# A change to a kernel

A Trainium2 kernel in raw Bass. Each change is traced through the code before it is run; then its result is given, and at the end why.

## The kernel

This version passes the check below. Parts that the changes do not touch are left out, as marked.

~~~python
import math
from contextlib import ExitStack
import numpy as np
import concourse.bass as bass
from concourse import mybir
def build_decoder(nc, t):
    F32 = mybir.dt.float32
    BF16 = mybir.dt.bfloat16
    I32 = mybir.dt.int32
    ALU = mybir.AluOpType
    ACT = mybir.ActivationFunctionType
    X = mybir.AxisListType.X
    ds = bass.ds
    P = 128
    S, BATCH, D = t["x"].shape
    NC = BATCH // P
    TOK = S * BATCH
    HEADS, DH = 16, D // 16
    CTX = t["ctx_1024"].shape[1]
    M = t["L0_xattn_projection"].shape[0]
    E, _, I = t["L0_ffn_rt_gate"].shape
    HALVES = I // P
    PAIRS = S * (S + 1) // 2 - 1
    PB = [0, 0, 2, 5]
    EPS_LN, EPS_X = 1e-5, 1e-6
    INV_SQRT_D = 1.0 / math.sqrt(D)
    INV_SQRT_DH = 1.0 / math.sqrt(DH)
# ... lines 28 to 30 left out
    AT_SCORE, AT_BASE, AT_TOKEN = D, D + 1, 2 * D + 1
    RW = 2 * D + 2
# ... lines 33 to 39 left out
    with ctx:
        def sb(name, shape, dt=F32):
            return ctx.enter_context(nc.sbuf_tensor(name, shape, dt))
        def sem(name):
            return ctx.enter_context(nc.semaphore(name))
        table = nc.dram_tensor("slot_table", (FILLER + P, RW), F32, kind="Internal").ap()
        ident = sb("ident", [P, P])
        before = sb("before", [P, P], BF16)
        ones16 = sb("ones16", [P, P], BF16)
        rev = sb("rev", [P, E])
        region = sb("region", [P, E])
# ... lines 51 to 57 stand in the diff
        w_t = sb("w_t", [P, 4 * P])
        bias = sb("bias", [P, 4 * P])
        beta = sb("beta", [P, HEADS])
        qscale = sb("qscale", [P, HEADS])
        proj = sb("proj", [M, D])
        proj_t = sb("proj_t", [D, M])
        ctx1 = sb("ctx1", [CTX, S * (D + 1)])
        ctx_t = sb("ctx_t", [D, S * CTX])
        rf_k = sb("rf_k", [CTX, S * M])
        kvz = sb("kvz", [M, S * (D + 1)])
        gate = sb("gate", [D, E])
        sh_gu = sb("sh_gu", [D, 2 * I])
        sh_dn = sb("sh_dn", [P, HALVES * D])
# ... lines 71 to 79 stand in the diff
        SW = (S - 1) * S * HEADS
        score = sb("score", [P, NC * SW])
        smax = sb("smax", [P, NC * (S - 1) * HEADS])
        ssub = sb("ssub", [P, NC * SW])
        prob = sb("prob", [P, NC * SW])
        ssum = sb("ssum", [P, NC * (S - 1) * HEADS])
# ... lines 86 to 92 stand in the diff
        ve = sb("ve", [P, NC * 2 * S])
        rs = sb("rs", [P, NC * 2 * S])
        x1 = sb("x1", [P, NC * CW])
        x1_t = sb("x1_t", [P, CW])
        rf_q = sb("rf_q", [M, CW])
        den = sb("den", [P, NC * S])
        rden = sb("rden", [P, NC * S])
        rows = sb("rows", [P, NC * S * RW])
        x2_t = sb("x2_t", [P, NC * CW])
        sg = sb("sg", [P, HALVES * CW])
        hid = sb("hid", [P, 2 * HALVES * CW])
# ... lines 104 to 107 left out
        hot = sb("hot", [P, NC * S * E], BF16)
        cum = sb("cum", [P, (NC * S + 1) * E], BF16)
        tsc = sb("tsc", [P, NC * S])
        rk = sb("rk", [P, NC * S * E])
        rkh = sb("rkh", [P, NC * S * E])
        pos = sb("pos", [P, NC * S], I32)
        cnt = sb("cnt", [1, E])
# ... lines 115 to 139 left out
        bank = [ctx.enter_context(nc.psum_tensor(f"bank{i}", [P, 512], F32)) for i in range(8)]
        ld_w, ld_bias, ld_beta, ld_ctx, ld_proj, ld_gate = map(
# ... lines 142 to 158 stand in the diff
            sem, ["r2_sb", "st2_sb", "mv2_sb", "ve2_sb", "rs2_sb", "x2_sb", "x2t_ps", "x2t_sb"])
        lg_ps, ltop_sb, leq_sb, lcand_sb, lfirst_sb, hot_sb, cum_sb, tsc_sb, sc_sb, rank_ps, rk_sb, rkh_sb, pos_sb = map(
            sem, ["lg_ps", "ltop_sb", "leq_sb", "lcand_sb", "lfirst_sb", "hot_sb", "cum_sb", "tsc_sb", "sc_sb",
                  "rank_ps", "rk_sb", "rkh_sb", "pos_sb"])
        scat, fill = sem("scat"), sem("fill")
        g_ps, sg_sb, hid_sb, sy_ps, rowb_sb = map(sem, ["g_ps", "sg_sb", "hid_sb", "sy_ps", "rowb_sb"])
# ... lines 165 to 172 left out
        def tile_of(buf, c, s, w=D, row=None):
            row = w if row is None else row
            return buf[:, ds((c * S + s) * row, w)]
        def chunk_of(buf, c, w):
            return buf[:, ds(c * w, w)]
        def rows_part(c, at, w):
            return rows[:, c * S * RW:(c + 1) * S * RW].rearrange("p (s w) -> p s w", s=S)[:, :, at:at + w]
        def qkv_part(c, s, part, n=1):
            v = qkv[:, ds((c * S + s) * 3 * D, n * 3 * D)].rearrange("p (j w) -> p j w", w=3 * D)
            return v[:, :, part * D:(part + 1) * D]
        def pair_products(engine, c, i):
            return engine.tensor_tensor(pq[:, PB[i] * D:(PB[i] + i + 1) * D].rearrange("p (j d) -> p j d", d=D),
                                        qkv_part(c, 0, 1, i + 1), qkv_part(c, i, 0).to_broadcast([P, i + 1, D]), ALU.mult)
        block = ctx.enter_context(nc.Block())
# ... lines 187 to 196 stand in the diff
                         t["L0_ffn_sh_down"].rearrange("(h p) d -> p h d", p=P)).then_inc(ld_sh, 16)
            gu = rt_gu[:].rearrange("p (e i) -> p e i", e=E)
            sp.dma_start(gu[:, :, 0:I], t["L0_ffn_rt_gate"].rearrange("e h i -> h e i")).then_inc(ld_rt, 16)
            sp.dma_start(gu[:, :, I:2 * I], t["L0_ffn_rt_up"].rearrange("e h i -> h e i")).then_inc(ld_rt, 16)
# ... lines 201 to 231 left out
        def _(g):
# ... lines 233 to 237 left out
            g.affine_select(out=before[:], in_=ones16[:], compare_op=ALU.is_gt, fill=0.0, base=0,
                            pattern=[[1, P]], channel_multiplier=-1).then_inc(k_mask, 1)
            g.memset(ctx1[:].rearrange("p (s w) -> p s w", s=S)[:, :, D:D + 1], 1.0)
            g.memset(score[:], -1e30)
            g.memset(upto[:], 1.0)
# ... lines 243 to 249 stand in the diff
                g.iota(col.bitcast(I32), pattern=[[BATCH, S], [1, 1]], base=c * P, channel_multiplier=1)
# ... lines 251 to 253 left out
            g.iota(bcol[:], pattern=[[1, NBP]], base=0, channel_multiplier=0, allow_small_or_imprecise_dtypes=True
                   ).then_inc(k_const, 1)
# ... lines 256 to 279 stand in the diff
                    at = c * S + s
                    if at:
                        g.wait_ge(cum_sb, at)
                    g.tensor_tensor(cum[:, (at + 1) * E:(at + 2) * E], cum[:, at * E:(at + 1) * E],
                                    hot[:, at * E:(at + 1) * E], ALU.add).then_inc(cum_sb, 1)
            def score_of(c):
                g.wait_ge(tsc_sb, c + 1)
                g.tensor_scalar(rows_part(c, AT_SCORE, 1), chunk_of(tsc, c, S).unsqueeze(2), 0.5, 0.5, ALU.mult, ALU.add).then_inc(sc_sb, 1)
            def scatter(c):
                g.wait_ge(pos_sb, c + 1)
                g.wait_ge(sc_sb, c + 1)
                g.wait_ge(rowb_sb, c + 1)
                for s in range(S):
                    g.indirect_dma_start(
# ... lines 294 to 312 stand in the diff
                g.wait_ge(ve3_sb, b + 1)
                g.tensor_tensor(rs3[:, r:r + 1], ve3[:, r:r + 1], mhalf[:, 0:1], ALU.pow).then_inc(rs3_sb, 1)
# ... lines 315 to 329 left out
                send(b % RING)
# ... lines 331 to 363 stand in the diff
            def shared_silu(c, h):
# ... lines 365 to 392 stand in the diff
                a.wait_ge(xst_ps, b + 1)
                a.copy(xs_t[:, q * D:(q + 1) * D], bank[q][:, 0:D]).then_inc(xst_sb, 1)
            def silu(b, q, r):
                a.wait_ge(gu_ps, b + 1)
                a.activation(si[:, q * I:(q + 1) * I], bank[2 + q][:, 0:I], ACT.Silu,
                             scale=slots[:, r * RW + AT_SCORE:r * RW + AT_SCORE + 1]).then_inc(si_sb, 1)
# ... lines 399 to 414 left out
                step(b, b % RING, NB - 1 - b)
# ... lines 416 to 436 stand in the diff
                    v.wait_ge(score_sb, 3 * c)
                pair_products(v, c, S - 1).then_inc(pq3_sb, 1)
            def scores(c):
                for i in range(1, S):
                    if i < S - 1:
                        v.wait_ge(pq_sb, 2 * c + i)
                    else:
                        v.wait_ge(pq3_sb, c + 1)
                    at = c * SW + (i - 1) * S * HEADS
                    v.tensor_reduce(score[:, at:at + (i + 1) * HEADS],
                                    pq[:, PB[i] * D:(PB[i] + i + 1) * D].rearrange("p (g d) -> p g d", d=DH),
                                    X, ALU.add).then_inc(score_sb, 1)
# ... lines 449 to 453 left out
            def softmax_max(c):
                v.wait_ge(score_sb, 3 * c + 3)
                v.tensor_reduce(chunk_of(smax, c, SQ), by_query(chunk_of(score, c, SW)), X, ALU.max).then_inc(smax_sb, 1)
            def softmax_sub(c):
                v.wait_ge(smax_sb, c + 1)
                v.tensor_tensor(by_query(chunk_of(ssub, c, SW)), by_query(chunk_of(score, c, SW)),
                                over_keys(chunk_of(smax, c, SQ)), ALU.subtract).then_inc(ssub_sb, 1)
            def softmax_sum(c):
                v.wait_ge(exp_sb, c + 1)
                v.tensor_reduce(chunk_of(ssum, c, SQ), by_query(chunk_of(prob, c, SW)), X, ALU.add).then_inc(ssum_sb, 1)
                v.wait_ge(ssum_sb, c + 1)
                v.reciprocal(chunk_of(srec, c, SQ), chunk_of(ssum, c, SQ)).then_inc(srec_sb, 1)
                v.wait_ge(srec_sb, c + 1)
                v.tensor_tensor(by_query(chunk_of(prob, c, SW)), by_query(chunk_of(prob, c, SW)),
                                over_keys(chunk_of(srec, c, SQ)), ALU.mult).then_inc(prob_sb, 1)
            def attend(c):
                v.wait_ge(prob_sb, c + 1)
                if c:
                    v.wait_ge(att_ps, c)
                for i in range(1, S):
                    n = (i + 1) * HEADS
                    at = c * SW + (i - 1) * S * HEADS
                    p = prob[:, at:at + n].rearrange("p (j h) -> p j h", h=HEADS)
                    v.tensor_tensor(
# ... lines 478 to 525 stand in the diff
                v.wait_ge(ltop_sb, c + 1)
                v.tensor_tensor(by_tile(chunk_of(leq, c, W)), lg, over_e(chunk_of(ltop, c, S)), ALU.is_equal).then_inc(leq_sb, 1)
                v.wait_ge(leq_sb, c + 1)
                v.tensor_tensor(by_tile(chunk_of(lcand, c, W)), by_tile(chunk_of(leq, c, W)),
# ... lines 530 to 533 left out
                v.tensor_tensor(by_tile(chunk_of(hot, c, W)), by_tile(chunk_of(lcand, c, W)),
                                over_e(chunk_of(lfirst, c, S)), ALU.is_equal).then_inc(hot_sb, 1)
            def place(c):
# ... lines 537 to 543 stand in the diff
                v.wait_ge(rkh_sb, c + 1)
                with nc.allow_low_precision(reason="row numbers are whole and under 2**24: exact in float32"):
                    v.tensor_reduce(chunk_of(pos, c, S), by_tile(chunk_of(rkh, c, W)), X, ALU.add).then_inc(pos_sb, 1)
            def shared_hidden(c, h):
# ... lines 548 to 550 left out
                at = ((c % 2) * HALVES + h) * CW
                v.tensor_tensor(hid[:, at:at + CW], sg[:, h * CW:(h + 1) * CW], bank[2 * h + 1][:], ALU.mult
                                ).then_inc(hid_sb, 1)
# ... lines 554 to 607 stand in the diff
                ins.then_inc(tab, 1)
                v.wait_ge(tab, step[0])
            for h in range(HALVES):
# ... lines 611 to 617 stand in the diff
            tabled(v.tensor_reduce(nblk[:], g3, X, ALU.add))
            m3 = nmask[:].rearrange("p (e f) -> p e f", e=E)
            tabled(v.tensor_tensor(m3, upto[:].rearrange("p (e f) -> p e f", e=E),
                                   nblk[:].unsqueeze(1).to_broadcast([1, E, E]), ALU.mult))
# ... lines 622 to 685 left out
        @block.tensor
# ... lines 687 to 719 stand in the diff
                for i in range(1, S):
                    pe.wait_ge(pv_sb, 3 * c + i)
                    for j in range(i + 1):
                        at = (PB[i] + j) * D
                        last = pe.matmul(bank[0][:, i * D:(i + 1) * D], pv[:, at:at + D], ident[:],
                                         start=j == 0, stop=j == i)
                last.then_inc(att_ps, 1)
# ... lines 727 to 849 stand in the diff
                    shared_up(c + 1)
                shared_down(c)
# ... lines 852 to 928 left out
~~~

## The check

Each version is built for the chip and then run in the instruction-level simulator with its race detector on. The run must end, and the outputs must be finite and agree with the reference within bounds. A version can fail by a data race, a semaphore race, a deadlock, NaN or inf, wrong values, a read of memory that it has not written, or a refusal by the build. The simulator fills memory that was never written with NaN and refuses most reads of bytes that still belong to an earlier tile. The race detector takes semaphore waits and drains, with what follows from them, as order. Queue order serves between TensorE's matmuls and transposes, except in the row-tile case below; on another engine it does not order a compute instruction's write after an earlier compute instruction's read, whatever the distance. It also counts as data races, when nothing orders them, two engines on one PSUM bank and 32-partition quadrant, reads included; two matmuls from different row tiles of one tiling mode into one bank and quadrant; and two Pool instructions in which different Q7 cores both read or both write the same 16 partitions, the cores being counted from each operand's start partition. A wait on an engine's compute instruction covers its earlier compute instructions. Most reads of SBUF or PSUM bytes last written under another tensor's name are refused, padding included.

## Change 1, to the kernel above

~~~diff
--- before.py
+++ after.py
@@ -51,7 +51,9 @@
         kcol = sb("kcol", [1, KB])
         bcol = sb("bcol", [1, NBP])
         upto = sb("upto", [1, E * E])
-        eps_ln = sb("eps_ln", [P, 1])
+        spread = sb("spread", [65, P], BF16)
+        bias3 = sb("bias3", [65, 4 * P], BF16)
+        brest = sb("brest", [65, 4 * P])
         mhalf = sb("mhalf", [P, S])
         filler = sb("filler", [P, RW])
         w_nat = sb("w_nat", [P, 4 * P])
@@ -71,9 +73,7 @@
         rt_gu = sb("rt_gu", [D, E * 2 * I])
         rt_dn = sb("rt_dn", [P, E * HALVES * D])
         CW = S * D
-        HW = CW // 2
         x0 = sb("x0", [P, NC * CW])
-        xb = sb("xb", [P, NC * CW])
         x0_t = sb("x0_t", [P, NC * CW])
         qkv = sb("qkv", [P, NC * S * 3 * D])
         pq = sb("pq", [P, PAIRS * D])
@@ -86,7 +86,6 @@
         srec = sb("srec", [P, NC * (S - 1) * HEADS])
         pv = sb("pv", [P, PAIRS * D])
         att_t = sb("att_t", [P, CW])
-        r1 = sb("r1", [P, CW])
         r2 = sb("r2", [P, CW])
         st = sb("st", [P, NC * 2 * S * 6])
         mv = sb("mv", [P, NC * 2 * S * 2])
@@ -142,17 +141,17 @@
             sem, ["ld_w", "ld_bias", "ld_beta", "ld_ctx", "ld_proj", "ld_gate"])
         ld_x = [sem(f"ld_x{c}") for c in range(NC)]
         ld_sh, ld_rt = sem("ld_sh"), sem("ld_rt")
-        k_zero, k_mask, k_const, k_cum0 = sem("k_zero"), sem("k_mask"), sem("k_const"), sem("k_cum0")
-        w_ps, w_sb, qs_sb, bq_sb, c_ps, c_sb, fk_ps, fk_sb, kv_ps, kv_sb = map(
-            sem, ["w_ps", "w_sb", "qs_sb", "bq_sb", "c_ps", "c_sb", "fk_ps", "fk_sb", "kv_ps", "kv_sb"])
-        x0t_ps, x0t_sb, qkv_ps, qkv_sb, pq_sb, xb_sb = map(
-            sem, ["x0t_ps", "x0t_sb", "qkv_ps", "qkv_sb", "pq_sb", "xb_sb"])
+        k_zero, k_mask, k_spread, k_const = sem("k_zero"), sem("k_mask"), sem("k_spread"), sem("k_const")
+        w_ps, w_sb, qs_sb, b3_sb, c_ps, c_sb, fk_ps, fk_sb, kv_ps, kv_sb = map(
+            sem, ["w_ps", "w_sb", "qs_sb", "b3_sb", "c_ps", "c_sb", "fk_ps", "fk_sb", "kv_ps", "kv_sb"])
+        x0t_ps, x0t_sb, qkv_ps, qkv_sb, pq_sb = map(
+            sem, ["x0t_ps", "x0t_sb", "qkv_ps", "qkv_sb", "pq_sb"])
         score_sb, smax_sb, ssub_sb, exp_sb, ssum_sb, srec_sb, prob_sb, pv_sb = map(
             sem, ["score_sb", "smax_sb", "ssub_sb", "exp_sb", "ssum_sb", "srec_sb", "prob_sb", "pv_sb"])
         att_ps, att_t_sb, ao_ps = map(sem, ["att_ps", "att_t_sb", "ao_ps"])
         pq3_sb = sem("pq3_sb")
-        r1_sb, st1_sb, mv1_sb, ve1_sb, rs1_sb, x1_sb = map(
-            sem, ["r1_sb", "st1_sb", "mv1_sb", "ve1_sb", "rs1_sb", "x1_sb"])
+        st1_sb, mv1_sb, ve1_sb, rs1_sb, x1_sb = map(
+            sem, ["st1_sb", "mv1_sb", "ve1_sb", "rs1_sb", "x1_sb"])
         x1t_ps, x1t_sb, fq_ps, fq_sb, xo_ps, den_sb, rden_sb = map(
             sem, ["x1t_ps", "x1t_sb", "fq_ps", "fq_sb", "xo_ps", "den_sb", "rden_sb"])
         r2_sb, st2_sb, mv2_sb, ve2_sb, rs2_sb, x2_sb, x2t_ps, x2t_sb = map(
@@ -187,10 +186,13 @@
         @block.sync
         def _(sp):
             sp.dma_start(x0[:, 0:CW].rearrange("p (s d) -> p s d", s=S), x_in[0]).then_inc(ld_x[0], 16)
-            for n, w in enumerate(("Wq", "Wk", "Wv", "Wo")):
+            for n, w in ((2, "Wv"), (3, "Wo")):
                 sp.dma_start(w_nat[:, n * P:(n + 1) * P], t[f"L0_attn_{w}"]).then_inc(ld_w, 16)
+            for n, w in ((0, "bq"), (1, "bk")):
+                sp.dma_start(bias[:, n * D:(n + 1) * D], t[f"L0_attn_{w}"].unsqueeze(0).to_broadcast([P, D])).then_inc(ld_bias, 16)
             for c in range(1, NC):
                 sp.dma_start(x0[:, c * CW:(c + 1) * CW].rearrange("p (s d) -> p s d", s=S), x_in[c]).then_inc(ld_x[c], 16)
+            sp.dma_start(gate[:], t["L0_ffn_gate_w"]).then_inc(ld_gate, 16)
             sp.dma_start(sh_gu[:, 0:I], t["L0_ffn_sh_gate"]).then_inc(ld_sh, 16)
             sp.dma_start(sh_gu[:, I:2 * I], t["L0_ffn_sh_up"]).then_inc(ld_sh, 16)
             sp.dma_start(sh_dn[:].rearrange("p (h d) -> p h d", h=HALVES),
@@ -243,7 +245,6 @@
             g.memset(filler[:, 0:AT_TOKEN], 0.0)
             g.memset(filler[:, AT_TOKEN:RW].bitcast(I32), NOTOK)
             g.memset(mhalf[:], -0.5)
-            g.memset(eps_ln[:], EPS_LN)
             g.memset(cum[:, 0:E], 0.0)
             for c in range(NC):
                 col = rows_part(c, AT_TOKEN, 1)
@@ -256,24 +257,19 @@
             g.wait_ge(k_const, 1)
             g.affine_select(out=upto[:], in_=upto[:], compare_op=ALU.is_ge, fill=0.0, base=0,
                             pattern=[[1, E], [-1, E]], channel_multiplier=0).then_inc(k_const, 1)
-            def residual_bias(c):
-                g.wait_ge(ld_x[c], 16)
-                bo = bias[:, 3 * D:4 * D].unsqueeze(1).to_broadcast([P, S, D])
-                g.tensor_tensor(chunk_of(xb, c, CW).rearrange("p (s d) -> p s d", s=S),
-                                chunk_of(x0, c, CW).rearrange("p (s d) -> p s d", s=S), bo, ALU.add).then_inc(xb_sb, 1)
             def products(c):
                 if c:
                     g.wait_ge(score_sb, 3 * c)
                 for i in range(1, S - 1):
                     g.wait_ge(qkv_sb, S * c + i + 1)
                     pair_products(g, c, i).then_inc(pq_sb, 1)
-            def rstd(n, c, h, mv_ready, ve_done, rs_done):
-                g.wait_ge(mv_ready, S * c + 2 * h + 2)
-                at = (c * 2 + n) * S + 2 * h
-                var = mv[:, at * 2:(at + 2) * 2].rearrange("p (s w) -> p s w", w=2)[:, :, 1:2]
-                g.tensor_scalar(ve[:, at:at + 2], var, EPS_LN, None, ALU.add).then_inc(ve_done, 1)
-                g.wait_ge(ve_done, 2 * c + h + 1)
-                g.tensor_tensor(rs[:, at:at + 2], ve[:, at:at + 2], mhalf[:, 0:2], ALU.pow).then_inc(rs_done, 1)
+            def rstd(n, c, mv_ready, ve_done, rs_done):
+                g.wait_ge(mv_ready, S * c + S)
+                at = (c * 2 + n) * S
+                var = mv[:, at * 2:(at + S) * 2].rearrange("p (s w) -> p s w", w=2)[:, :, 1:2]
+                g.tensor_scalar(ve[:, at:at + S], var, EPS_LN, None, ALU.add).then_inc(ve_done, 1)
+                g.wait_ge(ve_done, c + 1)
+                g.tensor_tensor(rs[:, at:at + S], ve[:, at:at + S], mhalf[:], ALU.pow).then_inc(rs_done, 1)
             def count(c):
                 g.wait_ge(hot_sb, c + 1)
                 for s in range(S):
@@ -294,19 +290,17 @@
                         out=table[:, :],
                         out_offset=bass.IndirectOffsetOnAxis(ap=pos[:, c * S + s:c * S + s + 1], axis=0),
                         in_=tile_of(rows, c, s, RW), in_offset=None).then_inc(scat, 16)
-            g.wait_ge(ld_bias, 64)
-            residual_bias(0)
-            products(0)
-            for c in range(NC):
-                for h in range(2):
-                    rstd(0, c, h, mv1_sb, ve1_sb, rs1_sb)
-                if c + 1 < NC:
-                    residual_bias(c + 1)
-                    products(c + 1)
-                for h in range(2):
-                    rstd(1, c, h, mv2_sb, ve2_sb, rs2_sb)
-                count(c)
-                score_of(c)
+            for tick in range(NC + 2):
+                c_a, c_b, c_c = tick, tick - 1, tick - 2
+                if c_c >= 0:
+                    rstd(1, c_c, mv2_sb, ve2_sb, rs2_sb)
+                if 0 <= c_a < NC:
+                    products(c_a)
+                if 0 <= c_b < NC:
+                    rstd(0, c_b, mv1_sb, ve1_sb, rs1_sb)
+                if c_c >= 0:
+                    count(c_c)
+                    score_of(c_c)
             for c in range(NC):
                 scatter(c)
             def rstd3(b, r):
@@ -331,33 +325,42 @@
         @block.scalar
         def _(a):
             a.dma_start(beta[:], t["L0_attn_beta"].unsqueeze(0).to_broadcast([P, HEADS])).then_inc(ld_beta, 16)
-            for n, w in enumerate(("bq", "bk", "bv", "bo")):
+            for n, w in ((0, "Wq"), (1, "Wk")):
+                a.dma_start(w_nat[:, n * P:(n + 1) * P], t[f"L0_attn_{w}"]).then_inc(ld_w, 16)
+            for n, w in ((2, "bv"), (3, "bo")):
                 a.dma_start(bias[:, n * D:(n + 1) * D], t[f"L0_attn_{w}"].unsqueeze(0).to_broadcast([P, D])).then_inc(ld_bias, 16)
+            a.wait_ge(ld_beta, 16)
+            a.activation(qscale[:], beta[:], ACT.Exp, scale=-1.0).then_inc(qs_sb, 1)
             a.dma_start(ctx1[:].rearrange("p (s w) -> p s w", s=S)[:, :, 0:D],
                         t["ctx_1024"].rearrange("s l d -> l s d")).then_inc(ld_ctx, 16)
             a.dma_start(proj[:], t["L0_xattn_projection"]).then_inc(ld_proj, 16)
-            a.dma_start(gate[:], t["L0_ffn_gate_w"]).then_inc(ld_gate, 16)
-            a.wait_ge(ld_beta, 16)
-            a.activation(qscale[:], beta[:], ACT.Exp, scale=-1.0).then_inc(qs_sb, 1)
+            a.wait_ge(w_ps, 1)
+            a.copy(w_t[:, D:4 * D], bank[3][:, D:4 * D]).then_inc(w_sb, 1)
             def copy_x0t(c):
                 a.wait_ge(x0t_ps, c + 1)
                 a.copy(chunk_of(x0_t, c, CW), bank[0][:]).then_inc(x0t_sb, 1)
+            def copy_qkv(c, s):
+                a.wait_ge(qkv_ps, S * c + s + 1)
+                a.copy(qkv[:, (c * S + s) * 3 * D:(c * S + s + 1) * 3 * D], bank[1 + s % 2][:, 0:3 * D]).then_inc(qkv_sb, 1)
             def exps(c):
                 a.wait_ge(ssub_sb, c + 1)
                 a.activation(chunk_of(prob, c, SW), chunk_of(ssub, c, SW), ACT.Exp).then_inc(exp_sb, 1)
             def copy_att(c):
                 a.wait_ge(att_ps, c + 1)
+                if c:
+                    a.wait_ge(ao_ps, c)
                 a.copy(att_t[:], bank[0][:]).then_inc(att_t_sb, 1)
-            def copy_x1t(c, h):
-                a.wait_ge(x1t_ps, 2 * c + h + 1)
-                a.copy(x1_t[:, h * HW:(h + 1) * HW], bank[4 + h][:, 0:HW]).then_inc(x1t_sb, 1)
-            def features_q(c, h):
-                a.wait_ge(fq_ps, 2 * c + h + 1)
-                a.activation(rf_q[:, h * HW:(h + 1) * HW], bank[4 + h][0:M, 0:HW], ACT.Exp, scale=INV_SQRT_D
-                             ).then_inc(fq_sb, 1)
-            def copy_x2t(c, h):
-                a.wait_ge(x2t_ps, 2 * c + h + 1)
-                a.copy(x2_t[:, c * CW + h * HW:c * CW + (h + 1) * HW], bank[4 + h][:, 0:HW]).then_inc(x2t_sb, 1)
+            def copy_x1t(c):
+                a.wait_ge(x1t_ps, c + 1)
+                a.copy(x1_t[:], bank[4][:]).then_inc(x1t_sb, 1)
+            def features_q(c):
+                a.wait_ge(fq_ps, c + 1)
+                if c:
+                    a.wait_ge(xo_ps, c)
+                a.activation(rf_q[:], bank[4][0:M, :], ACT.Exp, scale=INV_SQRT_D).then_inc(fq_sb, 1)
+            def copy_x2t(c):
+                a.wait_ge(x2t_ps, c + 1)
+                a.copy(chunk_of(x2_t, c, CW), bank[7][:]).then_inc(x2t_sb, 1)
             def score_tanh(c):
                 a.wait_ge(ltop_sb, c + 1)
                 a.activation(chunk_of(tsc, c, S), chunk_of(ltop, c, S), ACT.Tanh, scale=0.5).then_inc(tsc_sb, 1)
@@ -365,28 +368,35 @@
                 a.wait_ge(g_ps, 2 * c + h + 1)
                 a.activation(sg[:, h * CW:(h + 1) * CW], bank[2 * h][:], ACT.Silu).then_inc(sg_sb, 1)
             copy_x0t(0)
-            a.wait_ge(fk_ps, 1)
-            a.activation(rf_k[:], bank[6][0:CTX, 0:S * M], ACT.Exp, scale=INV_SQRT_D).then_inc(fk_sb, 1)
-            exps(0)
-            copy_att(0)
-            for c in range(NC):
-                if c + 1 < NC:
-                    copy_x0t(c + 1)
-                for h in range(2):
-                    copy_x1t(c, h)
-                for h in range(2):
-                    features_q(c, h)
-                if c + 1 < NC:
-                    exps(c + 1)
-                else:
-                    for h in range(HALVES):
-                        shared_silu(0, h)
-                for h in range(2):
-                    copy_x2t(c, h)
-                score_tanh(c)
-                if c + 1 < NC:
-                    copy_att(c + 1)
-            for c in range(1, NC):
+            for tick in range(NC + 2):
+                c_a, c_b, c_c = tick, tick - 1, tick - 2
+                if 0 <= c_a < NC:
+                    if tick:
+                        copy_x0t(c_a)
+                    for s in range(2):
+                        copy_qkv(c_a, s)
+                if 0 <= c_b < NC:
+                    copy_att(c_b)
+                if 0 <= c_a < NC:
+                    for s in range(2, S):
+                        copy_qkv(c_a, s)
+                if tick == 0:
+                    a.wait_ge(fk_ps, 1)
+                    a.activation(rf_k[:], bank[6][0:CTX, 0:S * M], ACT.Exp, scale=INV_SQRT_D).then_inc(fk_sb, 1)
+                if c_c >= 0:
+                    copy_x2t(c_c)
+                if 0 <= c_a < NC:
+                    exps(c_a)
+                if 0 <= c_b < NC:
+                    copy_x1t(c_b)
+                    features_q(c_b)
+                if c_c >= 0:
+                    score_tanh(c_c)
+                if tick == NC:
+                    for c in range(2):
+                        for h in range(HALVES):
+                            shared_silu(c, h)
+            for c in range(2, NC):
                 for h in range(HALVES):
                     shared_silu(c, h)
             def copy_xst(b, q):
@@ -416,21 +426,29 @@
         @block.vector
         def _(v):
             v.wait_ge(k_const, 1)
+            v.memset(spread[:], 0.0).then_inc(k_spread, 1)
+            v.wait_ge(k_spread, 1)
+            for part in range(3):
+                v.memset(spread[32 * part:32 * part + 1, :], 1.0).then_inc(k_spread, 1)
+            scale_b = qscale[:].unsqueeze(2).to_broadcast([P, HEADS, DH])
+            heads = lambda ap: ap.rearrange("p (h d) -> p h d", h=HEADS)
+            v.wait_ge(ld_bias, 64)
+            v.wait_ge(qs_sb, 1)
+            v.scalar_tensor_tensor(heads(bias[:, 0:D]), heads(bias[:, 0:D]), INV_SQRT_DH, scale_b,
+                                   ALU.mult, ALU.mult).then_inc(b3_sb, 1)
             v.wait_ge(w_ps, 1)
-            v.wait_ge(qs_sb, 1)
-            heads = lambda ap: ap.rearrange("p (h d) -> p h d", h=HEADS)
-            scale_b = qscale[:].unsqueeze(2).to_broadcast([P, HEADS, DH])
             v.scalar_tensor_tensor(heads(w_t[:, 0:D]), heads(bank[0][:, 0:D]), INV_SQRT_DH, scale_b,
                                    ALU.mult, ALU.mult).then_inc(w_sb, 1)
-            v.tensor_copy(w_t[:, D:4 * D], bank[0][:, D:4 * D]).then_inc(w_sb, 1)
-            v.wait_ge(ld_bias, 64)
-            v.scalar_tensor_tensor(heads(bias[:, 0:D]), heads(bias[:, 0:D]), INV_SQRT_DH, scale_b,
-                                   ALU.mult, ALU.mult).then_inc(bq_sb, 1)
-            def project_bias(c):
-                for s in range(S):
-                    v.wait_ge(qkv_ps, S * c + s + 1)
-                    v.tensor_tensor(qkv[:, ds((c * S + s) * 3 * D, 3 * D)], bank[1 + s % 2][:, 0:3 * D],
-                                    bias[:, 0:3 * D], ALU.add).then_inc(qkv_sb, 1)
+            with nc.allow_low_precision(reason="the three parts add up to the float32 bias"):
+                v.wait_ge(b3_sb, 1)
+                v.tensor_copy(bias3[:], bias[0:65, :]).then_inc(b3_sb, 1)
+                v.wait_ge(b3_sb, 2)
+                v.tensor_tensor(brest[:], bias[0:65, :], bias3[:], ALU.subtract).then_inc(b3_sb, 1)
+                v.wait_ge(b3_sb, 3)
+                v.tensor_copy(bias3[32:33, :], brest[32:33, :]).then_inc(b3_sb, 1)
+                v.tensor_copy(bias3[64:65, :], brest[64:65, :]).then_inc(b3_sb, 1)
+                v.wait_ge(b3_sb, 5)
+                v.tensor_tensor(bias3[64:65, :], brest[64:65, :], bias3[64:65, :], ALU.subtract).then_inc(b3_sb, 1)
             def products3(c):
                 v.wait_ge(qkv_sb, S * c + S)
                 if c:
@@ -478,48 +496,48 @@
                         pv[:, PB[i] * D:(PB[i] + i + 1) * D].rearrange("p (j h d) -> p j h d", h=HEADS, d=DH),
                         qkv_part(c, 0, 2, i + 1).rearrange("p j (h d) -> p j h d", d=DH),
                         p.unsqueeze(3).to_broadcast([P, i + 1, HEADS, DH]), ALU.mult).then_inc(pv_sb, 1)
-            def stats(n, c, h, src, ready, st_done, mv_done):
-                v.wait_ge(ready, 2 * c + h + 1)
-                for s in range(2 * h, 2 * h + 2):
+            def stats(n, c, src, st_done, mv_done):
+                for s in range(S):
                     at = (c * 2 + n) * S + s
                     v.bn_stats(st[:, at * 6:(at + 1) * 6], src[:, s * D:(s + 1) * D]).then_inc(st_done, 1)
-                for s in range(2 * h, 2 * h + 2):
+                for s in range(S):
                     at = (c * 2 + n) * S + s
                     v.wait_ge(st_done, S * c + s + 1)
                     v.bn_aggr(mv[:, at * 2:(at + 1) * 2], st[:, at * 6:(at + 1) * 6]).then_inc(mv_done, 1)
-            def normed(n, c, h, src, dst, row, rs_ready, done):
-                v.wait_ge(rs_ready, 2 * c + h + 1)
-                for s in range(2 * h, 2 * h + 2):
+            def stats1(c):
+                v.wait_ge(ao_ps, c + 1)
+                stats(0, c, bank[3], st1_sb, mv1_sb)
+            def stats2(c):
+                v.wait_ge(r2_sb, 2 * c + 2)
+                stats(1, c, r2, st2_sb, mv2_sb)
+            def normed(n, c, src, dst, row, rs_ready, done):
+                v.wait_ge(rs_ready, c + 1)
+                for s in range(S):
                     at = (c * 2 + n) * S + s
                     v.tensor_scalar(dst[:, (c * S + s) * row:(c * S + s) * row + D], src[:, s * D:(s + 1) * D],
                                     mv[:, at * 2:at * 2 + 1], rs[:, at:at + 1], ALU.subtract, ALU.mult).then_inc(done, 1)
-            def residual1(c, h):
-                v.wait_ge(ao_ps, c + 1)
-                v.wait_ge(xb_sb, c + 1)
-                if c:
-                    v.wait_ge(x1_sb, S * c)
-                v.tensor_tensor(r1[:, h * HW:(h + 1) * HW], bank[3][:, h * HW:(h + 1) * HW],
-                                xb[:, c * CW + h * HW:c * CW + (h + 1) * HW], ALU.add).then_inc(r1_sb, 1)
-            def residual2(c, h):
-                at = c * S + 2 * h
-                v.wait_ge(xo_ps, 2 * c + h + 1)
-                z = bank[6 + h][:].rearrange("p (s w) -> p s w", s=2)[:, :, D:D + 1]
-                v.tensor_scalar(den[:, at:at + 2].unsqueeze(2), z, EPS_X, None, ALU.add).then_inc(den_sb, 1)
-                v.wait_ge(den_sb, 2 * c + h + 1)
-                v.reciprocal(rden[:, at:at + 2], den[:, at:at + 2]).then_inc(rden_sb, 1)
-                v.wait_ge(rden_sb, 2 * c + h + 1)
+            def residual2(c):
+                at = c * S
+                v.wait_ge(xo_ps, c + 1)
+                for h in range(2):
+                    z = bank[5 + h][:].rearrange("p (s w) -> p s w", s=2)[:, :, D:D + 1]
+                    v.tensor_scalar(den[:, at + 2 * h:at + 2 * h + 2].unsqueeze(2), z, EPS_X, None, ALU.add).then_inc(den_sb, 1)
+                v.wait_ge(den_sb, 2 * c + 2)
+                v.reciprocal(rden[:, at:at + S], den[:, at:at + S]).then_inc(rden_sb, 1)
                 if c:
                     v.wait_ge(x2_sb, S * c)
-                for n in range(2):
-                    s = 2 * h + n
-                    last = v.scalar_tensor_tensor(
-                        r2[:, s * D:(s + 1) * D], bank[6 + h][:, n * 256:n * 256 + D],
-                        rden[:, c * S + s:c * S + s + 1], tile_of(x1, c, s), ALU.mult, ALU.add)
-                last.then_inc(r2_sb, 1)
+                v.wait_ge(rden_sb, c + 1)
+                for h in range(2):
+                    for n in range(2):
+                        s = 2 * h + n
+                        last = v.scalar_tensor_tensor(
+                            r2[:, s * D:(s + 1) * D], bank[5 + h][:, n * 256:n * 256 + D],
+                            rden[:, at + s:at + s + 1], tile_of(x1, c, s), ALU.mult, ALU.add)
+                    last.then_inc(r2_sb, 1)
             def route(c):
                 by_tile = lambda ap: ap.rearrange("p (s e) -> p s e", s=S)
                 over_e = lambda ap: ap.unsqueeze(2).to_broadcast([P, S, E])
-                lg = by_tile(bank[4][:, 0:S * E])
+                lg = by_tile(bank[7][:, 0:S * E])
                 W = S * E
                 v.wait_ge(lg_ps, c + 1)
                 v.tensor_reduce(chunk_of(ltop, c, S), lg, X, ALU.max).then_inc(ltop_sb, 1)
@@ -537,7 +555,7 @@
                 by_tile = lambda ap: ap.rearrange("p (s e) -> p s e", s=S)
                 W = S * E
                 v.wait_ge(rank_ps, c + 1)
-                v.tensor_tensor(by_tile(chunk_of(rk, c, W)), by_tile(bank[4][:, 0:W]),
+                v.tensor_tensor(by_tile(chunk_of(rk, c, W)), by_tile(bank[7][:, 0:W]),
                                 region[:].unsqueeze(1).to_broadcast([P, S, E]), ALU.add).then_inc(rk_sb, 1)
                 v.wait_ge(rk_sb, c + 1)
                 v.tensor_tensor(chunk_of(rkh, c, W), chunk_of(rk, c, W), chunk_of(hot, c, W), ALU.mult).then_inc(rkh_sb, 1)
@@ -554,54 +572,46 @@
             def shared_out(c):
                 v.wait_ge(sy_ps, c + 1)
                 v.tensor_tensor(rows_part(c, AT_BASE, D),
-                                bank[6 + c % 2][:].rearrange("p (s d) -> p s d", s=S), rows_part(c, 0, D),
+                                bank[4][:].rearrange("p (s d) -> p s d", s=S), rows_part(c, 0, D),
                                 ALU.add).then_inc(rowb_sb, 1)
-            v.wait_ge(bq_sb, 1)
-            project_bias(0)
-            v.wait_ge(c_ps, 1)
-            v.tensor_copy(proj_t[:], bank[5][:, 0:M]).then_inc(c_sb, 1)
-            v.tensor_copy(ctx_t[:], bank[5][:, M:M + S * CTX]).then_inc(c_sb, 1)
-            products3(0)
-            scores(0)
-            softmax_max(0)
-            softmax_sub(0)
-            v.wait_ge(kv_ps, 1)
-            for n in range(2):
-                v.tensor_scalar(kvz[:, 2 * n * (D + 1):2 * (n + 1) * (D + 1)].rearrange("p (s w) -> p s w", s=2),
-                                bank[6 + n][0:M, :].rearrange("p (s w) -> p s w", s=2)[:, :, 0:D + 1],
-                                1.0 / math.sqrt(M), None, ALU.mult).then_inc(kv_sb, 1)
-            softmax_sum(0)
-            attend(0)
-            for c in range(NC):
-                nxt = c + 1 < NC
-                for h in range(2):
-                    residual1(c, h)
-                for h in range(2):
-                    stats(0, c, h, r1, r1_sb, st1_sb, mv1_sb)
-                if nxt:
-                    project_bias(c + 1)
-                for h in range(2):
-                    normed(0, c, h, r1, x1, D, rs1_sb, x1_sb)
-                if nxt:
-                    products3(c + 1)
-                    scores(c + 1)
-                    softmax_max(c + 1)
-                    softmax_sub(c + 1)
-                for h in range(2):
-                    residual2(c, h)
-                for h in range(2):
-                    stats(1, c, h, r2, r2_sb, st2_sb, mv2_sb)
-                if nxt:
-                    softmax_sum(c + 1)
-                for h in range(2):
-                    normed(1, c, h, r2, rows, RW, rs2_sb, x2_sb)
-                if nxt:
-                    attend(c + 1)
-                else:
+            for tick in range(NC + 2):
+                c_a, c_b, c_c = tick, tick - 1, tick - 2
+                if tick == 0:
+                    v.wait_ge(c_ps, 1)
+                    v.tensor_copy(proj_t[:], bank[5][:, 0:M]).then_inc(c_sb, 1)
+                    v.tensor_copy(ctx_t[:], bank[5][:, M:M + S * CTX]).then_inc(c_sb, 1)
+                if c_c >= 0:
+                    residual2(c_c)
+                    stats2(c_c)
+                if 0 <= c_b < NC:
+                    stats1(c_b)
+                if 0 <= c_a < NC:
+                    products3(c_a)
+                if c_c >= 0:
+                    normed(1, c_c, r2, rows, RW, rs2_sb, x2_sb)
+                if 0 <= c_a < NC:
+                    scores(c_a)
+                    softmax_max(c_a)
+                    softmax_sub(c_a)
+                if 0 <= c_b < NC:
+                    normed(0, c_b, bank[3], x1, D, rs1_sb, x1_sb)
+                if tick == 0:
+                    v.wait_ge(kv_ps, 1)
+                    for n in range(2):
+                        v.tensor_scalar(kvz[:, 2 * n * (D + 1):2 * (n + 1) * (D + 1)].rearrange("p (s w) -> p s w", s=2),
+                                        bank[6 + n][0:M, :].rearrange("p (s w) -> p s w", s=2)[:, :, 0:D + 1],
+                                        1.0 / math.sqrt(M), None, ALU.mult).then_inc(kv_sb, 1)
+                if 0 <= c_a < NC:
+                    softmax_sum(c_a)
+                if c_c >= 0:
+                    route(c_c)
+                if 0 <= c_a < NC:
+                    attend(c_a)
+                if c_c >= 0:
+                    place(c_c)
+                if tick == NC:
                     for h in range(HALVES):
                         shared_hidden(0, h)
-                route(c)
-                place(c)
             step = [0]
             def tabled(ins):
                 step[0] += 1
@@ -611,7 +621,7 @@
                 shared_hidden(1, h)
             v.wait_ge(cnt_ps, 1)
             v.wait_ge(k_const, 2)
-            tabled(v.tensor_copy(cnt[:], bank[4][0:1, 0:E]))
+            tabled(v.tensor_copy(cnt[:], bank[7][0:1, 0:E]))
             g3 = gtk[:].rearrange("p (e k) -> p e k", e=E)
             tabled(v.tensor_tensor(g3, cnt[:].unsqueeze(2).to_broadcast([1, E, KB]),
                                    kcol[:].unsqueeze(1).to_broadcast([1, E, KB]), ALU.is_gt))
@@ -687,33 +697,34 @@
         def _(pe):
             pe.wait_ge(k_mask, 2)
             pe.wait_ge(ld_w, 64)
-            for n in range(4):
-                last = pe.transpose(bank[0][:, n * P:(n + 1) * P], w_nat[:, n * P:(n + 1) * P], ident[:])
+            pe.transpose(bank[0][:, 0:P], w_nat[:, 0:P], ident[:])
+            for n in range(1, 4):
+                last = pe.transpose(bank[3][:, n * P:(n + 1) * P], w_nat[:, n * P:(n + 1) * P], ident[:])
             last.then_inc(w_ps, 1)
             def x0_transposes(c):
-                if isinstance(c, int):
-                    pe.wait_ge(ld_x[c], 16)
-                if isinstance(c, int) and c == 0:
+                pe.wait_ge(ld_x[c], 16)
+                if c == 0:
                     pe.wait_ge(w_sb, 2)
+                elif c == 1:
+                    pe.wait_ge(x0t_sb, 1)
                 else:
-                    pe.wait_ge(att_t_sb, c)
+                    pe.wait_ge(att_t_sb, c - 1)
                 for s in range(S):
                     last = pe.transpose(bank[0][:, s * D:(s + 1) * D], tile_of(x0, c, s), ident[:])
                 last.then_inc(x0t_ps, 1)
-            def project(c):
+            def project(c, s):
                 pe.wait_ge(x0t_sb, c + 1)
-                for s in range(S):
-                    if not (isinstance(c, int) and c == 0):
-                        if s == 0:
-                            pe.wait_ge(qkv_sb, S * c - 1)
-                        if s == 1:
-                            pe.wait_ge(qkv_sb, S * c)
-                    if s >= 2:
-                        pe.wait_ge(qkv_sb, S * c + s - 1)
-                    pe.matmul(bank[1 + s % 2][:, 0:3 * D], tile_of(x0_t, c, s), w_t[:, 0:3 * D],
-                              start=True, stop=True).then_inc(qkv_ps, 1)
+                n = S * c + s
+                if n >= 2:
+                    pe.wait_ge(qkv_sb, n - 1)
+                if n == 0:
+                    pe.wait_ge(b3_sb, 6)
+                    pe.wait_ge(k_spread, 4)
+                pe.matmul(bank[1 + s % 2][:, 0:3 * D], tile_of(x0_t, c, s), w_t[:, 0:3 * D], start=True, stop=False)
+                pe.matmul(bank[1 + s % 2][:, 0:3 * D], spread[:], bias3[:, 0:3 * D], start=False, stop=True
+                          ).then_inc(qkv_ps, 1)
             def att_transposes(c):
-                pe.wait_ge(x0t_sb, c + 1)
+                pe.wait_ge(x0t_sb, min(c + 2, NC))
                 pe.wait_ge(qkv_sb, S * c + 1)
                 v0 = qkv[:, c * S * 3 * D + 2 * D:c * S * 3 * D + 3 * D]
                 pe.matmul(bank[0][:, 0:D], v0, ident[:], start=True, stop=True)
@@ -727,123 +738,130 @@
             def att_out(c):
                 pe.wait_ge(att_t_sb, c + 1)
                 if c:
-                    pe.wait_ge(r1_sb, 2 * c)
-                for s in range(S):
-                    last = pe.matmul(bank[3][:, s * D:(s + 1) * D], att_t[:, s * D:(s + 1) * D], w_t[:, 3 * D:4 * D],
-                                     start=True, stop=True)
+                    pe.wait_ge(x1_sb, S * c)
+                for s in range(S):
+                    o = bank[3][:, s * D:(s + 1) * D]
+                    pe.matmul(o, att_t[:, s * D:(s + 1) * D], w_t[:, 3 * D:4 * D], start=True, stop=False)
+                    pe.matmul(o, tile_of(x0_t, c, s), ident[:], start=False, stop=False)
+                    last = pe.matmul(o, spread[:], bias3[:, 3 * D:4 * D], start=False, stop=True)
                 last.then_inc(ao_ps, 1)
-            def x1_transposes(c, h):
-                pe.wait_ge(x1_sb, S * c + 2 * h + 2)
-                if c:
-                    pe.wait_ge(pos_sb, c)
-                else:
-                    pe.wait_ge(c_sb, 2)
-                for n in range(2):
-                    last = pe.transpose(bank[4 + h][:, n * D:(n + 1) * D], tile_of(x1, c, 2 * h + n), ident[:])
+            def x1_transposes(c):
+                pe.wait_ge(x1_sb, S * c + S)
+                if c:
+                    pe.wait_ge(fq_sb, c)
+                for s in range(S):
+                    last = pe.transpose(bank[4][:, s * D:(s + 1) * D], tile_of(x1, c, s), ident[:])
                 last.then_inc(x1t_ps, 1)
-            def features(c, h):
-                pe.wait_ge(x1t_sb, 2 * c + h + 1)
-                pe.matmul(bank[4 + h][0:M, 0:HW], proj_t[:], x1_t[:, h * HW:(h + 1) * HW], start=True, stop=True
-                          ).then_inc(fq_ps, 1)
-            def cross_out(c, h):
-                pe.wait_ge(fq_sb, 2 * c + h + 1)
-                if c:
-                    pe.wait_ge(r2_sb, 2 * c - 1 + h)
+            def features(c):
+                pe.wait_ge(x1t_sb, c + 1)
+                pe.matmul(bank[4][0:M, :], proj_t[:], x1_t[:], start=True, stop=True).then_inc(fq_ps, 1)
+            def cross_out(c):
+                pe.wait_ge(fq_sb, c + 1)
+                if c:
+                    pe.wait_ge(r2_sb, 2 * c)
                 else:
                     pe.wait_ge(kv_sb, 2)
-                for n in range(2):
-                    s = 2 * h + n
-                    last = pe.matmul(bank[6 + h][:, n * 256:n * 256 + D + 1], rf_q[:, s * D:(s + 1) * D],
+                for s in range(S):
+                    last = pe.matmul(bank[5 + s // 2][:, (s % 2) * 256:(s % 2) * 256 + D + 1], rf_q[:, s * D:(s + 1) * D],
                                      kvz[:, s * (D + 1):(s + 1) * (D + 1)], start=True, stop=True)
                 last.then_inc(xo_ps, 1)
-            def x2_transposes(c, h):
-                pe.wait_ge(x2_sb, S * c + 2 * h + 2)
-                pe.wait_ge(fq_sb, 2 * c + h + 1)
-                for n in range(2):
-                    last = pe.transpose(bank[4 + h][:, n * D:(n + 1) * D], tile_of(rows, c, 2 * h + n, D, RW), ident[:])
+            def x2_transposes(c):
+                pe.wait_ge(x2_sb, S * c + S)
+                if c:
+                    pe.wait_ge(pos_sb, c)
+                for s in range(S):
+                    last = pe.transpose(bank[7][:, s * D:(s + 1) * D], tile_of(rows, c, s, D, RW), ident[:])
                 last.then_inc(x2t_ps, 1)
             def logits(c):
-                pe.wait_ge(x2t_sb, 2 * c + 2)
-                for s in range(S):
-                    last = pe.matmul(bank[4][:, s * E:(s + 1) * E], tile_of(x2_t, c, s), gate[:], start=True, stop=True)
+                pe.wait_ge(x2t_sb, c + 1)
+                for s in range(S):
+                    last = pe.matmul(bank[7][:, s * E:(s + 1) * E], tile_of(x2_t, c, s), gate[:], start=True, stop=True)
                 last.then_inc(lg_ps, 1)
             def rank(c):
                 pe.wait_ge(hot_sb, c + 1)
                 pe.wait_ge(cum_sb, S * c + S)
                 W = S * E
-                pe.matmul(bank[4][:, 0:W], before[:], chunk_of(hot, c, W), start=True, stop=False)
-                pe.matmul(bank[4][:, 0:W], ones16[:], chunk_of(cum, c, W), start=False, stop=True).then_inc(rank_ps, 1)
+                pe.matmul(bank[7][:, 0:W], before[:], chunk_of(hot, c, W), start=True, stop=False)
+                pe.matmul(bank[7][:, 0:W], ones16[:], chunk_of(cum, c, W), start=False, stop=True).then_inc(rank_ps, 1)
             def shared_up(c):
                 for h in range(HALVES):
                     if c:
                         pe.wait_ge(hid_sb, 2 * c - 1 + h)
                     elif h == 0:
-                        pe.wait_ge(r1_sb, 2 * NC)
-                        pe.wait_ge(att_t_sb, NC)
-                        pe.wait_ge(qkv_sb, NC * S)
+                        pe.wait_ge(x2t_sb, 1)
+                        pe.wait_ge(x1_sb, NC * S)
                     pe.matmul(bank[2 * h + 1][:], sh_gu[:, I + h * P:I + (h + 1) * P], chunk_of(x2_t, c, CW),
                               start=True, stop=True)
                     pe.matmul(bank[2 * h][:], sh_gu[:, h * P:(h + 1) * P], chunk_of(x2_t, c, CW),
                               start=True, stop=True).then_inc(g_ps, 1)
             def shared_down(c):
                 pe.wait_ge(hid_sb, 2 * c + 2)
-                if c >= 2:
-                    pe.wait_ge(rowb_sb, c - 1)
+                if c:
+                    pe.wait_ge(rowb_sb, c)
                 else:
-                    pe.wait_ge(r2_sb, 2 * NC)
+                    pe.wait_ge(fq_sb, NC)
                 for s in range(S):
                     for h in range(HALVES):
                         at = ((c % 2) * HALVES + h) * CW + s * D
-                        last = pe.matmul(bank[6 + c % 2][:, s * D:(s + 1) * D], hid[:, at:at + D],
+                        last = pe.matmul(bank[4][:, s * D:(s + 1) * D], hid[:, at:at + D],
                                          sh_dn[:, h * D:(h + 1) * D], start=h == 0, stop=h == HALVES - 1)
                 last.then_inc(sy_ps, 1)
             x0_transposes(0)
-            project(0)
-            pe.wait_ge(ld_ctx, 16)
-            pe.wait_ge(ld_proj, 16)
-            pe.wait_ge(k_const, 1)
-            pe.transpose(bank[5][:, 0:M], proj[:], ident[0:M, 0:M])
-            c3 = ctx1[:].rearrange("p (s w) -> p s w", s=S)
-            for s in range(S):
-                last = pe.transpose(bank[5][:, M + s * CTX:M + (s + 1) * CTX], c3[:, s, 0:D], ident[0:CTX, 0:CTX])
-            last.then_inc(c_ps, 1)
-            pe.wait_ge(c_sb, 2)
-            for s in range(S):
-                last = pe.matmul(bank[6][0:CTX, s * M:(s + 1) * M], ctx_t[:, s * CTX:(s + 1) * CTX], proj_t[:],
-                                 start=True, stop=True)
-            last.then_inc(fk_ps, 1)
-            pe.wait_ge(fk_sb, 1)
-            for s in range(S):
-                last = pe.matmul(bank[6 + s // 2][0:M, (s % 2) * 256:(s % 2) * 256 + D + 1], rf_k[:, s * M:(s + 1) * M],
-                                 ctx1[:, s * (D + 1):(s + 1) * (D + 1)], start=True, stop=True)
-            last.then_inc(kv_ps, 1)
-            att_transposes(0)
-            att_out(0)
-            pe.wait_ge(ld_gate, 16)
-            pe.wait_ge(ld_sh, 48)
-            for c in range(NC):
-                if c + 1 < NC:
-                    x0_transposes(c + 1)
-                    project(c + 1)
-                for h in range(2):
-                    x1_transposes(c, h)
-                for h in range(2):
-                    features(c, h)
-                for h in range(2):
-                    cross_out(c, h)
-                if c + 1 == NC:
+            for tick in range(NC + 2):
+                c_a, c_b, c_c = tick, tick - 1, tick - 2
+                if 0 <= c_a < NC and tick:
+                    x0_transposes(c_a)
+                if c_c >= 0:
+                    cross_out(c_c)
+                if 0 <= c_a < NC:
+                    for s in range(2):
+                        project(c_a, s)
+                if 0 <= c_b < NC:
+                    att_transposes(c_b)
+                if 0 <= c_a < NC:
+                    for s in range(2, S):
+                        project(c_a, s)
+                if 0 <= c_b < NC:
+                    att_out(c_b)
+                if tick == 0:
+                    pe.wait_ge(ld_ctx, 16)
+                    pe.wait_ge(ld_proj, 16)
+                    pe.wait_ge(k_const, 1)
+                    pe.transpose(bank[5][:, 0:M], proj[:], ident[0:M, 0:M])
+                    c3 = ctx1[:].rearrange("p (s w) -> p s w", s=S)
+                    for s in range(S):
+                        last = pe.transpose(bank[5][:, M + s * CTX:M + (s + 1) * CTX], c3[:, s, 0:D], ident[0:CTX, 0:CTX])
+                    last.then_inc(c_ps, 1)
+                    pe.wait_ge(c_sb, 2)
+                    for s in range(S):
+                        last = pe.matmul(bank[6][0:CTX, s * M:(s + 1) * M], ctx_t[:, s * CTX:(s + 1) * CTX], proj_t[:],
+                                         start=True, stop=True)
+                    last.then_inc(fk_ps, 1)
+                    pe.wait_ge(fk_sb, 1)
+                    for s in range(S):
+                        last = pe.matmul(bank[6 + s // 2][0:M, (s % 2) * 256:(s % 2) * 256 + D + 1],
+                                         rf_k[:, s * M:(s + 1) * M],
+                                         ctx1[:, s * (D + 1):(s + 1) * (D + 1)], start=True, stop=True)
+                    last.then_inc(kv_ps, 1)
+                    pe.wait_ge(ld_gate, 16)
+                if c_c >= 0:
+                    x2_transposes(c_c)
+                if 0 <= c_b < NC:
+                    x1_transposes(c_b)
+                if c_c >= 0:
+                    logits(c_c)
+                if 0 <= c_b < NC:
+                    features(c_b)
+                if tick == NC:
+                    pe.wait_ge(ld_sh, 48)
                     shared_up(0)
-                for h in range(2):
-                    x2_transposes(c, h)
-                logits(c)
-                if c + 1 < NC:
-                    att_transposes(c + 1)
-                    att_out(c + 1)
-                rank(c)
-            shared_up(1)
-            shared_down(0)
+                if c_c >= 0:
+                    rank(c_c)
+                if tick == NC:
+                    shared_up(1)
+                    shared_down(0)
             pe.wait_ge(pos_sb, NC)
-            pe.matmul(bank[4][:, 0:E], ones16[:], cum[:, NC * S * E:(NC * S + 1) * E], start=True, stop=True
+            pe.matmul(bank[7][:, 0:E], ones16[:], cum[:, NC * S * E:(NC * S + 1) * E], start=True, stop=True
                       ).then_inc(cnt_ps, 1)
             for c in range(1, NC):
                 if c + 1 < NC:
~~~

### Trace

1. Hunks, in order.
- SBUF: `eps_ln`, `xb`, `r1`, `HW` go. `spread` [65,P] bf16, `bias3` [65,4P] bf16 and `brest` [65,4P] fp32 come.
- Semaphores: `k_cum0`, `bq_sb`, `xb_sb`, `r1_sb` go. `k_spread`, `b3_sb` come.
- Sync and scalar share the loads of the four W and four b; `gate` moves to sync.
- Pool: no `residual_bias`; `rstd` handles all S at once; order by tick.
- Scalar: copies `w_t[:, D:4D]` from bank 3, copies qkv from banks 1/2, whole-chunk x1t/features (bank 4) and x2t (bank 7), order by tick.
- Vector: builds `spread` and `bias3`; LN1 reads bank 3; cross output in banks 5/6; routing in bank 7; shared output in bank 4.
- Tensor: weight transposes into banks 0 and 3, bias and residual as extra matmuls, ticks, new waits.

2. Constants. D = 16·DH and `ident` transposes DxP tiles, with whole banks holding S·D = 512, so S=4, D=128. New SBUF is 256+1024+2048 bytes per partition. Removed are `xb` (2048·NC), `r1` (2048) and `eps_ln`. Growth is negative, so space closes.

3. Does the three-part bias order its writes? Spread: the zero memset raises `k_spread` to 1, a wait follows, and three one-row memsets at partitions 0, 32, 64 bring it to 4. For the bias, scaling gives `b3_sb`=1, `bias3[:]` copy 2, `brest` 3, two row copies 4 and 5, and the final subtract 6. Each dependent operation has a wait: 1, 2, 3, 5. The row copies overwrite `bias3` only after `wait_ge(b3_sb, 3)`, so the subtract's read has ended. The bf16 outputs sit inside `allow_low_precision`.

4. Are the values right? `bias` is broadcast to all partitions, so row 0 holds hi, row 32 holds round(b−hi), and row 64 holds round((b−hi)−mid). Rows between hold hi but meet zeros in `spread`; all 65 rows are written, so no NaN enters. The matmul `spread.T @ bias3` sums the three into every output row, which is close to the full fp32 bias. K=65 starting at 0 is not a different row tile from K=128 at 0.

5. `project(0,0)` waits `b3_sb` 6 and `k_spread` 4. The loads: `ld_bias` receives 2·16 from each of two queues and is only waited at 64, the full count. `ld_w` likewise. `w_sb` receives one from scalar and one from vector; the only printed wait is 2, which needs both. No ambiguous semaphore value there.

6. Weights: transposes write bank 0 and bank 3, and `w_ps` hangs on the last. Vector reads bank 0, scalar reads bank 3: different banks. `x0_transposes(0)` waits `w_sb` 2 before bank 0 is written again, and bank 3's next write in `att_out(0)` is later still.

7. qkv banks. n=0,1 use fresh banks 1, 2. n=2 waits `qkv_sb` 1, n=7 waits 6: the copy of n−2 is done each time. Only scalar raises `qkv_sb` now, in order s=0..3.

8. Bank 0 alternation. `x0_transposes(1)` waits `x0t_sb` 1. `att_transposes(0)` waits `x0t_sb` 2. `x0_transposes(2)` waits `att_t_sb` 1. At the end, `att_transposes(NC-1)` has no x0 transpose before it and waits `x0t_sb` NC; is copy_att(NC-2) known done? `att_out(NC-2)` in the previous tick waited `att_t_sb` NC−1 on the same queue, which settles it.

9. `att_t` reuse: `copy_att(c)` waits `ao_ps` c. Bank 3: `att_out(c)` waits `x1_sb` S·c, so stats and normed of c−1 are over. The product `x0_t.T @ ident` restores x0, and bo comes from columns 3D:4D of `bias3`. The four groups in the bank run one after another, so a start flag clears only finished groups' bits. LN1 then reads one PSUM tensor input per instruction, legal for VectorE.

10. LN1: `rstd` waits `mv1_sb` 4c+4, then `ve1_sb` c+1. `normed` waits `rs1_sb` c+1, which implies the mv writes. `mhalf` [P,4] matches `ve[:, at:at+S]` and was written before the Pool's own `k_const` wait.

11. Bank 4: `x1_transposes(c)` waits `fq_sb` c, `features(c)` waits `x1t_sb` c+1. `x1_t` is rewritten by `copy_x1t(c)` after `x1t_ps` c+1, behind the `fq_sb` c wait, so features(c−1) has read it. `rf_q` is guarded by `xo_ps` c.

12. Banks 5/6: `cross_out(0)` waits `kv_sb` 2; vector's earlier reads of bank 5 (`c_sb`) and of 6/7 are covered. `cross_out(c)` waits `r2_sb` 2c. In `residual2`, both den writes precede `den_sb` 2c+2, and `rden_sb` c+1 matches one increment per chunk. `r2` overwriting waits `x2_sb` S·c. Its read of `x1` follows `xo_ps`, which derives from `x1_sb`.

13. Bank 7: `x2_transposes(c)` waits `pos_sb` c; logits wait `x2t_sb` c+1; rank waits `hot_sb` c+1, after the two reads of the logits. The count matmul waits `pos_sb` NC. These close.

14. Deadlock, tick 0. PE: x0, project 0..3, then ctx transposes. Vector has finished `bias3` and waits `c_ps`; scalar copies qkv without vector's help, then `rf_k`. Vector goes on to scores, `softmax_sub`, then `kv_ps`, which needs only `fk_sb`. Scalar's `exps(0)` follows. No cycle.

15. Middle tick t. Vector: residual2(t−2) needs cross_out(t−2), whose inputs are from tick t−1. stats1(t−1) needs att_out, needing copy_att and attend(t−1) of the earlier tick. products3(t) needs project(t,3), before att_out on PE. normed(1,t−2) needs the Pool's first task. scores need Pool products, which stand behind that task and need qkv and the earlier tick's scores. Scalar's copy_x2t precedes exps; of this tick's vector work PE x2_transposes needs only normed(1), earlier on vector than `softmax_sum`. normed(0) needs Pool rstd(0) after products. route needs logits after x1_transposes, which needs normed(0). place needs rank, after features, after copy_x1t. All acyclic.

16. Tick NC. `shared_up(0)` waits `x1_sb` NC·S, which through `ao_ps` and `att_t_sb` NC covers banks 0 to 3. rank(NC−2) precedes `shared_up(1)`, whose `hid_sb` 1 comes from vector after place(NC−2). `shared_up(1)` reads x2_t of chunk 1 with no own wait; logits(NC−2) waited `x2t_sb` NC−1, enough for NC≥3. BATCH is not printed, so NC=2 cannot be excluded on the page, though `range(2, NC)` suggests more. Silu(1,h) overwrites `sg` only after `g_ps` 3, behind `hid_sb`. `shared_down(0)` takes bank 4 after `fq_sb` NC.

17. `shared_down(c)` now waits `rowb_sb` c, one stricter. PE order is up(2), down(1), up(3), down(2). Vector's later order of `shared_out` against `shared_hidden` is left out; out(0) before hidden(3) would run, hidden(3) first would stall. The expert phase's banks are left out too, but its gathers follow scatters that wait `rowb_sb`. Uses of removed names in left-out lines cannot be seen.

18. Weighing: no printed line shows a fault. The riskiest new access is the attention/x0 sharing of bank 0 at skewed ticks, closed by `pe.wait_ge(x0t_sb, min(c + 2, NC))` and `pe.wait_ge(att_t_sb, c - 1)`. Residual doubt is the single bank 4 for the shared output. The forecast is a pass.

Verdict before the run: it passes the check (chance of passing: 80 in 100).

### Result

The version passed the check.

## Why change 1 passed

A near version failed with a data race:

~~~text
RaceCondition: Serialization hazard (Pool instruction with Q7 core 0 writing SBUF partitions 32-47 then Pool instruction with Q7 core 2 writing SBUF partitions 32-47): the earlier instruction is Pool instruction #18 and engine Pool is only synchronized with Pool instructions through #16 when the current instruction issues; two Q7 cores both reading, or both writing, the same 16 SBUF partitions at the same time can corrupt data and hang the Pool engine (seen on trn2 hardware). Make the Pool engine wait for the earlier instruction's completion before it issues the current one.
Earlier instruction:
[cut]
~~~

From that version to this one:

~~~diff
--- before.py
+++ after.py
@@ -246,8 +246,4 @@
             g.memset(filler[:, AT_TOKEN:RW].bitcast(I32), NOTOK)
             g.memset(mhalf[:], -0.5)
-            g.memset(spread[:], 0.0).then_inc(k_spread, 1)
-            g.wait_ge(k_spread, 1)
-            for part in range(3):
-                g.memset(spread[32 * part:32 * part + 1, :], 1.0).then_inc(k_spread, 1)
             g.memset(cum[:, 0:E], 0.0)
             for c in range(NC):
@@ -431,4 +427,8 @@
         def _(v):
             v.wait_ge(k_const, 1)
+            v.memset(spread[:], 0.0).then_inc(k_spread, 1)
+            v.wait_ge(k_spread, 1)
+            for part in range(3):
+                v.memset(spread[32 * part:32 * part + 1, :], 1.0).then_inc(k_spread, 1)
             scale_b = qscale[:].unsqueeze(2).to_broadcast([P, HEADS, DH])
             heads = lambda ap: ap.rearrange("p (h d) -> p h d", h=HEADS)
~~~

The new place most easily broken is the filling of `spread`, which needs one-row writes starting at partitions 0, 32 and 64. Here VectorE does it: `v.memset(spread[:], 0.0).then_inc(k_spread, 1)`, `v.wait_ge(k_spread, 1)`, three row memsets, and the matmul waits `pe.wait_ge(k_spread, 4)`. No Q7 core is involved.

The near version had the same lines on Pool, followed directly by `g.memset(cum[:, 0:E], 0.0)`. The cores are counted from the operand's start partition, so `spread[32:33, :]` is written by core 0 on the group 32-47. The `cum` memset starts at 0, so its core 2 writes 32-47. The message names that pairing, core 0 then core 2, with the earlier one #18 and synchronization only through #16. Likely #16 is the zero memset, covered by `g.wait_ge(k_spread, 1)`, #18 the row at 32, and the later instruction the `cum` memset. The bytes differ; the rule concerns partitions shared by different cores. It comes from the message and the stated check, and the hazard is real on trn2.

After the move, the Pool memsets printed around `cum` all start at partition 0, so core and partitions agree. The bias, bank and tick waits also held in the simulator; that settles nothing about the chip.

The trace in hindsight. Step 3 comes nearest: it counts `k_spread` 1 to 4 and `b3_sb` 1 to 6 correctly. It never asks why the row memsets sit on VectorE or what Q7 cores would do with starts 32 and 64, so the near version's fault was not considered, and step 18 names bank 0 as the riskiest access instead. The bank and tick reasons are sound as far as printed.

Step 16 rested on an unprinted NC and step 17 on left-out lines (`shared_out` against `shared_hidden`, expert banks, removed names); the pass settles these for the tested shape.

To carry over. When a change adds Pool writes that start at a partition other than 0, count the Q7 cores from each operand's start and look for a completion wait before the neighbouring Pool instructions, even where they write different tensors.
